# A change to a kernel

A Trainium2 kernel in raw Bass. Each change is traced through the code before it is run; then its result is given, and at the end why.

## The inputs

From the reference program:

~~~python
kernel_name = 'mk_conv_seq_d2_conv_nchw256_258f44'
~~~

The reference program's inputs, by name, type and shape:

~~~text
x: float32 [4, 256, 64, 64]
L0_conv_theta_w: float32 [128, 256]
L0_conv_theta_b: float32 [128]
L0_conv_phi_w: float32 [128, 256]
L0_conv_phi_b: float32 [128]
L0_conv_g_w: float32 [128, 256]
L0_conv_g_b: float32 [128]
L0_conv_w_w: float32 [256, 128]
L0_conv_w_b: float32 [256]
L0_conv_gamma: float32 [256]
L0_conv_beta: float32 [256]
L1_conv_theta_w: float32 [32, 256]
L1_conv_theta_b: float32 [32]
L1_conv_phi_w: float32 [32, 256]
L1_conv_phi_b: float32 [32]
L1_conv_g_w: float32 [128, 256]
L1_conv_g_b: float32 [128]
L1_conv_out_w: float32 [256, 128]
L1_conv_out_b: float32 [256]
L1_conv_gamma: float32 [1]
~~~

## The kernel

This version passes the check below. Parts that the changes do not touch are left out, as marked.

~~~python
from contextlib import ExitStack
import concourse.bass as bass
from concourse import mybir
F32 = mybir.dt.float32
F32R = mybir.dt.float32r
ALU = mybir.AluOpType
ACT = mybir.ActivationFunctionType
AX = mybir.AxisListType
P = 128
B, C, HW = 4, 256, 4096
W_IMG = 64
KT = C // P
CH = 512
NC = HW // CH
NP = B * NC
TL = CH // P
J = HW // 4
JC = J // P
D = C // 8
DV = C // 2
W1 = 2 * D + DV
PCH = CH // 4
NS = NP * TL
LEAD = 11
AHEAD = 2 * TL
LAG = 2
BN_EPS = 1e-5
EXP_LN_SET = 6
XRING = 8
XTR = 4
XSR = LEAD + 2
# ... lines 32 to 52 stand in the diff
        def sem(name):
            return ctx.enter_context(nc.semaphore(name))
        with nc.sbuf_tensor("first", [P, XSR * 2 * KT * CH], F32) as first:
            pass
        with nc.sbuf_tensor("first_r", [P, XSR * 2 * KT * CH], F32R) as first_r:
            pass
        xs = sb("xs", [P, XSR, 2, KT, CH], F32R)
        xt_in = first[:, 0:XRING * KT * CH].rearrange("p (s t c) -> p s t c", s=XRING, t=TL)
        xstage = sb("xstage", [P, 2, KT, CH])
        ef = sb("ef", [P, 2 * 2 * CH])
        expT = ef[:, :].rearrange("p (a j n) -> p a j n", a=2, j=2)
        ptf = sb("ptf", [P, 2 * 2 * 2 * CH], F32R)
        xT_half = [m.rearrange("p (a t h c) -> p a t h c", a=2, t=TL, h=2)
                   for m in (ptf[:, :], first_r[:, XRING * KT * CH:XRING * KT * CH + 2 * 2 * KT * CH])]
        pT = ptf[:, :].rearrange("p (a h j n) -> p a h j n", a=2, h=2, j=2)
        theta4 = sb("theta4", [P, TH4, CH], F32R)
        phi4 = sb("phi4", [P, 2, J], F32R)
        gpool = sb("gpool", [P, GPRING, PCH])
        graw = sb("graw", [P, PCH])
# ... lines 72 to 82 left out
        woh = sb("woh", [P, C], F32R)
        wol = sb("wol", [P, C], F32R)
        ident = sb("ident", [P, P])
        sm = sb("sm", [P, S_W])
        vc = sb("vc", [P, V_W])
        nmax = sb("nmax", [P, 2, TL])
        den = sb("den", [P, 2, TL])
        lnden = sb("lnden", [P, TL])
        shift = sb("shift", [P, TL])
        shift_r = sb("shift_r", [P, TL], F32R)
        shift2 = sb("shift2", [P, 2, TL])
        shiftT = sb("shiftT", [2 * TL, P])
        psum = ctx.enter_context(nc.psum_tensor("psum", [P, 8, 512], F32))
        B_E2, B_E1, B_O, B_TG, B_Y = 0, 2, 4, 5, 6
        scr_theta = nc.dram_tensor("scr_theta", [NP, 2 * D, CH], F32)
        scr_phi = nc.dram_tensor("scr_phi", [B, 2, D, J], F32)
        scr_shift = nc.dram_tensor("scr_shift", [NP, 2 * TL, P], F32)
        scr_w = nc.dram_tensor("scr_w", [2, P, W_SET], F32)
        xin = [sem(f"xin{i}") for i in range(XRING)]
        consts = sem("consts")
        tr_hi = sem("tr_hi")
        tr_lo = sem("tr_lo")
        acc_done = sem("acc_done")
# ... lines 106 to 111 stand in the diff
        mid_mm = sem("mid_mm")
        mid_ev = sem("mid_ev")
        chain = sem("chain")
        variance = sem("variance")
        root = sem("root")
        sw_ready = sem("sw_ready")
        su_mm = sem("su_mm")
        su_ev = sem("su_ev")
        bias_mm = sem("bias_mm")
        bias_ev = sem("bias_ev")
        w_mm = sem("w_mm")
        w_sum = sem("w_sum")
        w_hi = sem("w_hi")
        w_lo = sem("w_lo")
        w_saved = sem("w_saved")
        wx_back = sem("wx_back")
        wp_back = sem("wp_back")
        xst = [sem(f"xst{i}") for i in range(2)]
        xs_hi = sem("xs_hi")
# ... lines 131 to 159 left out
        sh_ev = sem("sh_ev")
        sh_saved = sem("sh_saved")
        sh_row = [sem(f"sh_row{i}") for i in range(TH4)]
        e2_mm = sem("e2_mm")
        ex2 = sem("ex2")
        pt_hi = sem("pt_hi")
        pt_lo = sem("pt_lo")
        pv_mm = sem("pv_mm")
        o_hi = sem("o_hi")
        o_lo = sem("o_lo")
        y_mm = sem("y_mm")
        y_ev = sem("y_ev")
        stored = sem("stored")
        x_v = x.rearrange("b (k p) n -> b p k n", p=P)
        xT_v = xT_in.rearrange("b (c p t) k -> b c p t k", c=NC, p=P)
        out_v = out.rearrange("b (k p) n -> b p k n", p=P)
        def mid(off, n):
            return first[:, off:off + n]
        def cst(off, n):
# ... lines 179 to 191 stand in the diff
        def s1_s(b):
            return mid(O_S1 + 512 * (b % 2), 512)
        def hl_s(b):
            return mid(O_HL + 512 * (b % 2), 512)
        def t32(b):
            return mid(O_T32 + KT * EW * (b % 2), KT * EW)
        def xT(n):
            return xT_half[n % XTR // 2][:, n % 2]
        def smc(off, n=1, parts=P):
            return sm[0:parts, off:off + n]
        def wmid(b, off, n):
# ... lines 203 to 211 stand in the diff
        def parts(p):
            if p < LEAD and p % 2 == 1:
                return oh[0:D], ol[0:D], oh[D:2 * D, 0:PCH], ol[D:2 * D, 0:PCH]
            return tph[0:D], tpl[0:D], phh[D:2 * D], phl[D:2 * D]
        def wait_saved(engine, p):
            if p >= 0:
                engine.wait_ge(tp_saved[p % 2], 64 * (p // 2 + 1))
        def last_with_parts(p):
            return p - 2 if p < LEAD else p - 1
        def theta_bank(p):
            return B_TG if p >= LEAD else B_O + p % 2
        def g_bank(p):
            return B_TG if p >= LEAD else B_Y
        def turned_g(p):
            return psum[:, B_TG if p >= NC else B_Y + 1, 0:P]
        def turned_shift(m):
            return psum[0:2 * TL, B_TG if m >= 1 else B_Y + 1, 0:P]
        def energy_banks(e):
            o = B_E2 if e < AHEAD - 1 and e % 2 == 1 else B_E1
            return psum[:, o:o + 2]
        block = ctx.enter_context(nc.Block())
        @block.sync
        def _(sp):
            for n in range(NP):
                b, c = divmod(n, NC)
                if n >= XRING:
# ... lines 238 to 241 left out
                    else:
                        sp.wait_ge(dacc, m // NC + 1)
                sp.dma_start(xt_in[:, n % XRING], xT_v[b, c]).then_inc(xin[n % XRING], 16)
                if n >= 2 and n - 2 < N_CONST:
                    sp.dma_start(*const_loads[n - 2]).then_inc(consts, 16)
# ... lines 247 to 260 left out
            def load_theta(m):
                if m >= TH4:
                    sp.wait_ge(e2_mm, TL * (m - TH4 + 1))
# ... lines 264 to 266 left out
            def load_phi(b):
                wait_saved(sp, NC * (b + 1) - 2)
                wait_saved(sp, NC * (b + 1) - 1)
                if b >= 2:
                    sp.wait_ge(e2_mm, TL * NC * (b - 1))
                for q in range(3):
                    sp.dma_start(phi4[D * q:D * (q + 1), b % 2].bitcast(F32), scr_phi[b, q // 2]).then_inc(ph4, 16)
            def row_shift(m):
                sp.wait_ge(sh_ev, m + 1)
                sp.dma_start(scr_shift[m], shiftT[:]).then_inc(sh_saved, 16)
                sp.wait_ge(sh_saved, 16 * (m + 1))
                sp.dma_start(theta4[3 * D:3 * D + 2, m % TH4].bitcast(F32),
                             scr_shift[m].rearrange("(h r) n -> h (r n)", h=2)).then_inc(sh_row[m % TH4], 16)
            load_x(0)
            load_x(1)
            for p in range(LEAD):
                load_x(p + 2)
                if p >= 1:
                    save_tp(p - 1)
                if p == NC:
# ... lines 287 to 293 stand in the diff
            save_tp(LEAD - 1)
            row_shift(0)
            for t in range(NP + 2):
                p = t + LEAD
                if t >= 2:
                    b, c = divmod(t - 2, NC)
                    sp.wait_ge(y_ev, KT * (t - 1))
                    sp.dma_start(out_v[b, :, :, c * CH:(c + 1) * CH], ostage[:]).then_inc(stored, 16)
                if p + 2 < NP:
                    load_x(p + 2)
                if t + 3 < NP:
                    load_theta(t + 3)
                for b in (2, 3):
                    if t == (0 if b == 2 else NC * (b - 1) - LEAD + 1):
                        sp.wait_ge(w_saved, 16)
                        sp.wait_ge(g_mm, NC * (b - 1))
                        sp.dma_start(wset[:, b % 2, W_X:W_SET].bitcast(F32), scr_w[b - 2, :, W_X:W_SET]).then_inc(wp_back, 16)
                    if t == NC * (b - 1) + 1:
# ... lines 312 to 321 left out
        def _(pool):
            nc.gpsimd.memset(smc(S_ONE), 1.0 / HW).then_inc(ones_set, 1)
# ... lines 324 to 326 left out
            for n in range(NP):
                b, c = divmod(n, NC)
                if c == 1:
# ... lines 330 to 333 left out
                    nc.gpsimd.tensor_tensor(acc(b), xt_in[:, (n - 1) % XRING], xt_in[:, n % XRING], ALU.add).then_inc(acc_done, 2)
                elif c in POOL_CHUNKS and c > 1:
                    pool.wait_ge(xin[n % XRING], 16 * (n // XRING + 1))
                    pool.wait_ge(acc_done, NC * b + (2 if c == 3 else c if c != 6 else 5))
                    nc.gpsimd.tensor_tensor(acc(b), acc(b), xt_in[:, n % XRING], ALU.add).then_inc(acc_done, 2 if c - 1 in DVE_CHUNKS else 1)
            def split_hi(p):
# ... lines 340 to 342 left out
                nc.gpsimd.tensor_scalar(xs[:, p % XSR, 0], xstage[:, p % 2], 1.0, 1.0, ALU.mult, ALU.mult).then_inc(xs_hi, 1)
            def split_lo(p):
                pool.wait_ge(xs_hi, p + 1)
                pool.wait_ge(xs_lo, p)
                nc.gpsimd.tensor_tensor(xs[:, p % XSR, 1], xstage[:, p % 2], xs[:, p % XSR, 0], ALU.subtract).then_inc(xs_lo, 1)
            def theta_hi(p):
                pool.wait_ge(th_sum, p + 1)
                wait_saved(pool, last_with_parts(p))
                nc.gpsimd.tensor_scalar(parts(p)[0], tp[0:D], 1.0, 1.0, ALU.mult, ALU.mult).then_inc(th_hi, 1)
            def theta_lo(p):
                pool.wait_ge(th_hi, p + 1)
                nc.gpsimd.tensor_tensor(parts(p)[1], tp[0:D], parts(p)[0], ALU.subtract).then_inc(th_lo, 1)
            def split_phi(p):
# ... lines 356 to 359 left out
                nc.gpsimd.tensor_scalar(parts(p)[2], phip[D:2 * D], 1.0, 1.0, ALU.mult, ALU.mult).then_inc(phi_hi, 1)
                pool.wait_ge(phi_hi, p + 1)
                nc.gpsimd.tensor_tensor(parts(p)[3], phip[D:2 * D], parts(p)[2], ALU.subtract).then_inc(phi_lo, 1)
                pool.wait_ge(phi_lo, p + 1)
            def bias_g(p):
# ... lines 365 to 368 left out
                nc.gpsimd.tensor_scalar(gpool[:, p % GPRING], graw[:], smc(S_BG + b), 0.0, ALU.add, ALU.add).then_inc(g_bias, 1)
            def probs_hi(s):
# ... lines 371 to 375 left out
                nc.gpsimd.tensor_scalar(pT[:, s % 2, 0], expT[:, s % 2], 1.0, 1.0, ALU.mult, ALU.mult).then_inc(pt_hi, 1)
            for p in range(LEAD):
# ... lines 378 to 380 left out
            split_hi(LEAD)
            split_lo(LEAD)
            for s in range(NS):
                t, q = divmod(s, TL)
                p = t + LEAD
# ... lines 386 to 396 left out
        def _(act):
            def gram_out(b):
                act.wait_ge(gram_mm, NC * (b + 1))
                if b >= 2:
                    act.wait_ge(mid_ev, STAGES * (b - 2) + 1)
                for m in range(KT):
                    ins = nc.scalar.activation(kk(hl_s(b))[:, m], psum[:, 4 + 2 * (b % 2) + m, 256:512], ACT.Copy, scale=1.0 / HW)
                ins.then_inc(gram_hl, 1)
            for n in range(NP):
# ... lines 406 to 408 left out
                nc.scalar.copy(xT(n)[:, :, 0], xt_in[:, n % XRING]).then_inc(tr_hi, 1)
                if n % NC == 0 and n > 0:
                    gram_out(n // NC - 1)
            gram_out(B - 1)
            def split_hi(p):
# ... lines 414 to 416 left out
                if p == 6:
                    act.wait_ge(w_lo, B)
# ... lines 419 to 424 left out
            def y_out(t, m):
# ... lines 426 to 429 left out
                nc.scalar.activation(ostage[:, m], psum[:, B_Y + m], ACT.Identity,
                                     bias=smc(S_FB + 2 * b + m)).then_inc(y_ev, 1)
            def theta_out(p):
# ... lines 433 to 439 left out
                nc.scalar.activation(tp[:], psum[0:2 * D, theta_bank(p)], ACT.Identity,
                                     bias=smc(S_BT + b, 1, 2 * D)).then_inc(th_sum if p < LEAD else th_half, 1)
# ... lines 442 to 444 left out
            def weight_hi(b):
                act.wait_ge(w_sum, b + 1)
                nc.scalar.copy(kk(wmid(b, W_TA, KT * P))[:, :, 0:2 * D], kk(t32(b))[:, :, XG:EW])
                nc.scalar.copy(kk(wmid(b, W_GH, KT * DV)), kk(t32(b))[:, :, C:XG])
                nc.scalar.copy(kk(wmid(b, W_XH, KT * C)), kk(t32(b))[:, :, 0:C]).then_inc(w_hi, 1)
            def exponent1(e):
                m, r = divmod(e, TL)
# ... lines 452 to 454 left out
                nc.scalar.activation(energy_banks(e), energy_banks(e), ACT.Exp, bias=nmax[:, m % 2, r:r + 1],
                                     accum_out=den[:, m % 2, r:r + 1]).then_inc(ex1, 1)
                if r == TL - 1:
# ... lines 458 to 461 left out
            def exponent2(s):
# ... lines 463 to 465 left out
                nc.scalar.activation(expT[:, s % 2], psum[:, B_E2:B_E2 + 2], ACT.Exp).then_inc(ex2, 1)
            def attn_hi(t):
                act.wait_ge(pv_mm, TL * (t + 1))
                if t >= 1:
                    act.wait_ge(y_mm, KT * t)
                else:
                    wait_saved(act, LEAD - 2)
                nc.scalar.copy(oh[:], psum[:, B_O]).then_inc(o_hi, 1)
            act.wait_ge(variance, 1)
            nc.scalar.activation(smc(S_RT, 2), smc(S_VAR, 2), ACT.Sqrt).then_inc(root, 1)
# ... lines 476 to 479 left out
            for p in range(LEAD):
                theta_out(p)
                theta_hi(p)
                if p + 2 < LEAD:
                    split_hi(p + 2)
                if 1 <= p < B:
# ... lines 486 to 490 left out
            for s in range(NS + LAG + 4):
                t, q = divmod(s, TL)
                p = t + LEAD
                if s < NS:
                    exponent2(s)
                if s + AHEAD - 1 < NS:
                    exponent1(s + AHEAD - 1)
                if q == 0 and 2 <= t <= NP + 1:
                    y_out(t - 2, 1)
                if q == 1 and 1 <= t <= NP:
                    attn_hi(t - 1)
                if q == 2 and p < NP:
                    theta_out(p)
                if q == 3 and 1 <= t <= NP:
                    y_out(t - 1, 0)
        @block.tensor
        def _(pe):
            def split_product(o, wh, wl, vh, vl, start, stop):
                nc.tensor.matmul(o, wh, vh, start=start, stop=False)
                nc.tensor.matmul(o, wl, vh, start=False, stop=False)
                return nc.tensor.matmul(o, wh, vl, start=False, stop=stop)
            def gram(n):
                b, c = divmod(n, NC)
                pe.wait_ge(tr_lo, n + 1)
# ... lines 515 to 576 stand in the diff
            pe.wait_ge(sw_ready, 1)
            for m in range(KT):
                nc.tensor.transpose(psum[:, B_E1, m * P:(m + 1) * P], sw_s[:, m], ident[:])
            for m in range(KT):
                ins = nc.tensor.matmul(psum[:, B_E1, C:EW], sw_s[:, m], ew_s[:, m, C:EW], start=(m == 0), stop=(m == KT - 1))
            ins.then_inc(su_mm, 1)
            def bias_product():
                d_v = smc(S_D, 2 * B).rearrange("p (b m) -> p b m", m=2)
                for m in range(KT):
                    nc.tensor.matmul(psum[0:2 * D, B_Y, 0:B], ew_s[:, m, XG:EW], d_v[:, :, m], start=(m == 0), stop=(m == KT - 1))
                for m in range(KT):
                    ins = nc.tensor.matmul(psum[:, B_Y, B:2 * B], ew_s[:, m, C:XG], d_v[:, :, m], start=(m == 0), stop=(m == KT - 1))
                ins.then_inc(bias_mm, 1)
            def weight_product(b):
                if b == 0:
                    pe.wait_ge(su_ev, 1)
                else:
                    pe.wait_ge(w_sum, b)
                for m in range(KT):
                    ins = nc.tensor.matmul(psum[:, B_E1 + m, 0:EW], v_s(b)[:, m * P:(m + 1) * P], su_s, start=True, stop=True)
                ins.then_inc(w_mm, 1)
            def project_theta(p, shifts=0):
# ... lines 599 to 605 left out
                if p >= LEAD:
                    pe.wait_ge(sh_ev, shifts)
                elif p >= 2:
                    pe.wait_ge(th_sum, p - 1)
                o, w, x = psum[:, theta_bank(p)], wset[:, b % 2], xs[:, p % XSR]
                for k in range(KT):
                    if p < LEAD:
# ... lines 613 to 618 left out
            def project_g(p):
                b = p // NC
                if p >= LEAD:
                    pe.wait_ge(th_sum, p + 1)
                elif p >= 1:
# ... lines 624 to 626 left out
                o, w, x = psum[:, g_bank(p)], wset[:, b % 2], xs[:, p % XSR]
# ... lines 628 to 631 left out
            def turn_g(p, gs, shifts):
# ... lines 633 to 639 left out
                nc.tensor.transpose(turned_g(p), gpool[:, p % GPRING], ident[:]).then_inc(gt_mm, 1)
            def turn_shift(m, turned, gs):
# ... lines 642 to 647 left out
                nc.tensor.transpose(turned_shift(m), shift2[:].rearrange("p h r -> p (h r)"), ident[:]).then_inc(sh_mm, 1)
            def energies1(e):
                m, r = divmod(e, TL)
# ... lines 651 to 657 left out
                elif e >= 2:
                    pe.wait_ge(ex1, e - 1)
                else:
                    pe.wait_ge(w_sum, B)
# ... lines 662 to 665 left out
            def energies2(s):
                t, q = divmod(s, TL)
# ... lines 668 to 672 left out
                else:
                    pe.wait_ge(one_rows, 1)
                    pe.wait_ge(ex1, AHEAD - 2)
                    pe.wait_ge(th_sum, LEAD)
                    pe.wait_ge(g_raw, LEAD)
                for jj in range(2):
                    ins = nc.tensor.matmul(psum[:, B_E2 + jj], phi4[0:3 * D + 2, b % 2, (2 * q + jj) * P:(2 * q + jj + 1) * P],
                                           theta4[0:3 * D + 2, t % TH4], start=True, stop=True)
                ins.then_inc(e2_mm, 1)
            def attend(s):
                t, q = divmod(s, TL)
# ... lines 684 to 690 left out
                for jj in range(2):
                    ins = split_product(psum[:, B_O], gT[:, b % 2, 0, 2 * q + jj], gT[:, b % 2, 1, 2 * q + jj],
                                        pT[:, s % 2, 0, jj], pT[:, s % 2, 1, jj],
                                        q == 0 and jj == 0, q == TL - 1 and jj == 1)
                ins.then_inc(pv_mm, 1)
            def x1_part(t, m):
# ... lines 697 to 705 left out
                for k in range(KT):
                    cols = slice(k * C + m * P, k * C + (m + 1) * P)
                    ins = split_product(psum[:, B_Y + m], w[:, W_XH:W_XL][:, cols], w[:, W_XL:W_GH][:, cols],
                                        x[:, 0, k], x[:, 1, k], k == 0, False)
                ins.then_inc(xp_mm, 1)
            def convolve(t, m):
# ... lines 712 to 714 left out
                split_product(psum[:, B_Y + m], woh[:, m * P:(m + 1) * P], wol[:, m * P:(m + 1) * P], oh[:], ol[:],
# ... lines 716 to 718 left out
            for p in range(LEAD):
# ... lines 720 to 723 left out
                if 1 <= p < B:
                    weight_product(p)
            for e in range(AHEAD):
                energies1(e)
                if e == TL + 2:
                    turn_shift(0, NC, 0)
            for s in range(NS + LAG + 3):
                t, q = divmod(s, TL)
                p = t + LEAD
# ... lines 733 to 740 left out
                if LAG <= s < NS + LAG:
                    attend(s - LAG)
                if q == 0 and 1 <= t and t + NC - 1 < NP:
                    turn_g(t + NC - 1, min(p, NP), t + 1)
                if q == 1 and t + 1 < NP:
                    turn_shift(t + 1, min(t + NC, NP), min(p, NP))
                if q == 2 and 1 <= t <= NP:
                    convolve(t - 1, 0)
                if q == 3 and p < NP:
                    project_g(p)
                if s + AHEAD < NS:
                    energies1(s + AHEAD)
        @block.vector
        def _(dve):
            tt, ts, stt, cp = nc.vector.tensor_tensor, nc.vector.tensor_scalar, nc.vector.scalar_tensor_tensor, nc.vector.tensor_copy
            steps = [0]
            def then(ins):
                steps[0] += 1
                ins.then_inc(chain, 1)
# ... lines 760 to 768 stand in the diff
                if b >= 1:
                    dve.wait_ge(mid_mm, STAGES * (b - 1) + 1)
                nc.vector.tensor_reduce(tsum_s, acc(b).rearrange("p t c -> p c t"), AX.X, ALU.add).then_inc(tsum, 1)
            def image_result(b, stage):
# ... lines 773 to 824 stand in the diff
                return sm[:, off:off + 2 * B].rearrange("p (b m) -> p b m", m=2)[:, :, m]
            def all_images(off):
# ... lines 827 to 843 stand in the diff
            then(nc.vector.tensor_reduce(smc(S_VAR, 2), smc(S_DEV, 8).rearrange("p (b m) -> p m b", m=2), AX.X, ALU.add))
            ts(smc(S_VAR, 2), smc(S_VAR, 2), 1.0 / B, BN_EPS, ALU.mult, ALU.add).then_inc(variance, 1)
            dve.wait_ge(root, 1)
            v, r, h = smc(S_VAR, 2), smc(S_S, 2), smc(S_DEV, 2)
            then(nc.vector.reciprocal(r, smc(S_RT, 2)))
            then(tt(h, r, r, ALU.mult))
            then(tt(h, h, v, ALU.mult))
            then(ts(h, h, -0.5, 1.5, ALU.mult, ALU.add))
            then(tt(r, r, h, ALU.mult))
            then(tt(r, r, vc[:, V_GAM:V_GAM + 2], ALU.mult))
# ... lines 854 to 860 stand in the diff
            ins.then_inc(sw_ready, 1)
            dve.wait_ge(sw_ready, 1)
            then(ts(smc(S_GB, 2), vc[:, V_BO:V_BO + 2], vc[:, V_G:V_G + 1], None, ALU.mult))
            for m in range(KT):
                ts(per_image(S_FB, m), per_image(S_D, m), smc(S_GB + m), None, ALU.add)
            dve.wait_ge(su_mm, 1)
            cp(su_s, psum[:, B_E1, 0:EW]).then_inc(su_ev, 1)
            def weight_sum(b):
                dve.wait_ge(w_mm, b + 1)
                tt(t32(b).rearrange("p (k n) -> p k n", k=KT), psum[:, B_E1:B_E1 + 2, 0:EW], ew_s, ALU.add).then_inc(w_sum, 1)
            def weight_lo(b):
                dve.wait_ge(w_hi, b + 1)
                ta, tb = kk(wmid(b, W_TA, KT * P)), kk(wmid(b, W_TB, KT * P))
                ts(tb[:, :, 0:2 * D], kk(ident[:]), 0.0, None, ALU.mult)
                cp(tb[:, :, 2 * D:4 * D], kk(t32(b))[:, :, XG:EW])
                tt(ta[:, :, 2 * D:4 * D], kk(t32(b))[:, :, XG:EW], ta[:, :, 0:2 * D], ALU.subtract)
                tt(kk(wmid(b, W_GL, KT * DV)), kk(t32(b))[:, :, C:XG], kk(wmid(b, W_GH, KT * DV)), ALU.subtract)
                tt(kk(wmid(b, W_XL, KT * C)), kk(t32(b))[:, :, 0:C], kk(wmid(b, W_XH, KT * C)), ALU.subtract).then_inc(w_lo, 1)
            def split_x(p):
                dve.wait_ge(xs_hi, p + 1)
                tt(xs[:, p % XSR, 1], xstage[:, p % 2], xs[:, p % XSR, 0], ALU.subtract).then_inc(xs_lo, 1)
# ... lines 882 to 885 left out
            ts(smc(S_BT, B, 2 * D), psum[0:2 * D, B_Y, 0:B], vc[0:2 * D, V_BTP:V_BTP + 1], None, ALU.add)
            ts(smc(S_BG, B), psum[:, B_Y, B:2 * B], vc[:, V_BG:V_BG + 1], None, ALU.add).then_inc(bias_ev, 1)
            then(ts(mid(O_GWO, C), wo_s, vc[:, V_G:V_G + 1], None, ALU.mult))
            then(cp(woh[:], mid(O_GWO, C)))
            tt(wol[:], mid(O_GWO, C), woh[:], ALU.subtract).then_inc(wo_done, 1)
            def theta_sum(p):
                dve.wait_ge(th_half, p - LEAD + 1)
                tt(tp[:], psum[2 * D:4 * D, theta_bank(p)], tp[:], ALU.add).then_inc(th_sum, 1)
            def phi_out(p):
                dve.wait_ge(th_sum, p + 1)
                if p >= 1:
                    dve.wait_ge(phi_lo, p)
                    if p >= LEAD:
                        wait_saved(dve, last_with_parts(p))
                nc.vector.tensor_reduce(phip[D:2 * D].rearrange("p (r c) -> p r c", c=W_IMG // 2),
                                        tp[D:2 * D].rearrange("p (r i c j) -> p r c i j", i=2, j=2, c=W_IMG // 2),
                                        AX.XY, ALU.max).then_inc(phi_pool, 1)
                if p < LEAD:
                    return
                dve.wait_ge(phi_pool, p + 1)
                cp(phh[D:2 * D], phip[D:2 * D]).then_inc(phi_hi, 1)
                dve.wait_ge(phi_hi, p + 1)
                tt(phl[D:2 * D], phip[D:2 * D], phh[D:2 * D], ALU.subtract).then_inc(phi_lo, 1)
            def pool_g(p):
# ... lines 910 to 912 left out
                nc.vector.tensor_reduce(graw[:].rearrange("p (r c) -> p r c", c=W_IMG // 2),
                                        psum[:, g_bank(p)].rearrange("p (r i c j) -> p r c i j", i=2, j=2, c=W_IMG // 2),
                                        AX.XY, ALU.max).then_inc(g_raw, 1)
            def split_g(p):
                b, c = divmod(p, NC)
                dve.wait_ge(gt_mm, p + 1)
                if b >= 2:
                    dve.wait_ge(pv_mm, TL * NC * (b - 1))
                if p >= NC:
                    cp(gT[:, b % 2, 0, c], turned_g(p)).then_inc(gt_hi, 1)
                dve.wait_ge(gt_hi, p + 1)
                tt(gT[:, b % 2, 1, c], turned_g(p), gT[:, b % 2, 0, c], ALU.subtract).then_inc(gt_lo, 1)
            def row_max(e):
                m, r = divmod(e, TL)
                dve.wait_ge(e1_mm, e + 1)
                if m >= 2 and r == 0:
                    dve.wait_ge(ex1, TL * (m - 1))
                    dve.wait_ge(sh_all, m - 1)
                nc.vector.tensor_reduce(nmax[:, m % 2, r:r + 1], energy_banks(e), AX.XY, ALU.max, negate=True).then_inc(mx, 1)
            def make_shift(m):
                dve.wait_ge(ln_done, m + 1)
                tt(shift[:], nmax[:, m % 2], lnden[:], ALU.subtract).then_inc(sh_all, 1)
                dve.wait_ge(sh_all, m + 1)
                cp(shift_r[:], shift[:]).then_inc(sh_hi, 1)
# ... lines 937 to 939 left out
                cp(shift2[:, 0], shift_r[:])
                tt(shift2[:, 1], shift[:], shift_r[:], ALU.subtract).then_inc(sh_two, 1)
            def shift_out(m):
# ... lines 943 to 945 left out
                cp(shiftT[:], turned_shift(m)).then_inc(sh_ev, 1)
            def probs_lo(s):
                dve.wait_ge(pt_hi, s + 1)
                tt(pT[:, s % 2, 1], expT[:, s % 2], pT[:, s % 2, 0], ALU.subtract).then_inc(pt_lo, 1)
            def attn_lo(t):
                dve.wait_ge(o_hi, t + 1)
                tt(ol[:], psum[:, B_O], oh[:], ALU.subtract).then_inc(o_lo, 1)
            for p in range(LEAD):
                if p + 1 < LEAD:
# ... lines 955 to 957 left out
                if 1 <= p < B:
# ... lines 959 to 961 left out
                if 1 <= p < B:
                    weight_lo(p)
            for e in range(AHEAD - 1):
                row_max(e)
                if e == TL + 1:
                    make_shift(0)
            shift_out(0)
            for s in range(NS + LAG + 2):
                t, q = divmod(s, TL)
                p = t + LEAD
# ... lines 972 to 987 left out
                if q == 2 and 1 <= t and p - 1 < NP:
                    phi_out(p - 1)
def kernel(**inputs):
    import numpy as np
    import concourse.bacc as bacc
    from concourse.bass_utils import run_bass_kernel_spmd
    def a(name):
        return np.asarray(inputs[name])
    def tiles(w):
        return np.ascontiguousarray(w.reshape(KT, P, -1).transpose(1, 0, 2).reshape(P, -1))
    def col(v):
        return tiles(v.reshape(-1, 1)) if v.size == C else v.reshape(-1, 1)
    xin = a("x").reshape(B, C, HW)
    f = xin.dtype
    btp = np.zeros((P, 1), f)
    btp[0:D, 0] = a("L1_conv_theta_b")
    btp[D:2 * D, 0] = a("L1_conv_phi_b")
    w1T = np.concatenate([a("L1_conv_g_w"), a("L1_conv_theta_w"), a("L1_conv_phi_w")]).T
# ... lines 1006 to 1021 stand in the diff
    }
    nc = bacc.Bacc("TRN2", target_bir_lowering=False, num_devices=1)
    args = [nc.dram_tensor("in_" + n, v.shape, mybir.dt.from_np(v.dtype), kind="ExternalInput").ap() for n, v in arrays.items()]
    out = nc.dram_tensor("out_y", (B, C, HW), F32, kind="ExternalOutput").ap()
    nonlocal_then_attention(nc, *args, out)
    r = run_bass_kernel_spmd(nc, [{"in_" + n: np.ascontiguousarray(v) for n, v in arrays.items()}], core_ids=[0])
    return r.results[0]["out_y"].reshape(B, C, 64, 64)
~~~

## The check

Each version is built for the chip and then run in the instruction-level simulator with its race detector on. The run must end, and the outputs must be finite and agree with the reference within bounds. A version can fail by a data race, a semaphore race, a deadlock, NaN or inf, wrong values, a read of memory that it has not written, or a refusal by the build. The simulator fills memory that was never written with NaN and refuses most reads of bytes that still belong to an earlier tile.

## Change 1, to the kernel above

~~~diff
--- before.py
+++ after.py
@@ -32,21 +32,37 @@
 GPRING = 4
 TH4 = 4
 O_ACC, O_DACC, O_TSUM, O_S1, O_HL = 12288, 14336, 15360, 15616, 16640
-O_E, O_T1, O_GB, O_MN, O_VT, O_EVT, O_F, O_MREP, O_CST = \
-    17664, 18176, 18432, 18560, 18688, 18944, 19200, 19328, 19584
+C2 = C + 4
+O_E = O_HL + 1024
+O_T1 = O_E + KT * C2
+O_VT = O_T1 + C
+O_VE = O_VT + C
+O_A = O_VE + C2
+O_GB = O_A + KT * C
+O_Q = O_GB + P
+O_R = O_Q + KT * C2
+O_JUNK = O_R + C2
+O_CST = O_JUNK + KT * C
 O_T32, O_GWO = 12288, 14336
-O_WPG, O_WT, O_WTT, O_WWT, O_WW, O_EW, O_WO, O_BGB, O_END = \
-    [O_CST + o for o in (0, 512, 768, 1024, 1280, 1536, 2432, 2688, 2816)]
-O_V, O_SU, O_SW, O_JUNK = 0, 1040, 1488, 1744
+O_WP = O_CST
+O_WG = O_WP + C
+O_WTB = O_WG + C
+O_WWT = O_WTB + C2
+O_WW = O_WWT + C
+O_EW = O_WW + C
+O_WO = O_EW + KT * (C + W1)
+O_BGB = O_WO + C
+O_END = O_BGB + P
+O_V, O_SU, O_SW = 0, B * C2, B * C2 + C + W1
 EW = C + W1
 XG = C + DV
 W_XH, W_XL, W_GH, W_GL, W_TA, W_TB, W_SET = 0, KT * C, 2 * KT * C, 2 * KT * C + KT * DV, 2 * KT * XG, 2 * KT * XG + KT * P, 2 * KT * XG + 2 * KT * P
 W_X = W_GH
-S_M, S_TB, S_Q, S_CW, S_WB, S_CB, S_MU, S_DEV, S_VAR, S_S, S_D, S_FB, S_BT, S_BG, S_GB, S_RT, S_AM, S_ONE, S_W = \
-    0, 8, 16, 24, 40, 48, 56, 58, 66, 68, 70, 78, 86, 90, 94, 96, 98, 106, 107
-V_BT, V_WB, V_GAM, V_BETA, V_BO, V_BTP, V_BG, V_G, V_BP, V_W = 0, 1, 3, 5, 7, 9, 10, 11, 12, 13
-STAGES = 7
-def nonlocal_then_attention(nc, xT_in, x, wpgT, wt, wtT, wwT, ww, ew, woT, bgB, cols, eye, out):
+S_M, S_Q, S_CW, S_U, S_MU, S_DEV, S_VAR, S_S, S_D, S_FB, S_BT, S_BG, S_GB, S_RT, S_AM, S_ONE, S_W = \
+    0, 8, 16, 32, 40, 42, 50, 52, 54, 62, 70, 74, 78, 80, 82, 90, 91
+V_WB, V_GAM, V_BETA, V_BO, V_BTP, V_BG, V_G, V_BP, V_W = 0, 2, 4, 6, 8, 9, 10, 11, 12
+STAGES = 5
+def nonlocal_then_attention(nc, xT_in, x, wp, wgT, wtb, wwT, ww, ew, woT, bgB, cols, eye, out):
     with ExitStack() as ctx:
         def sb(name, shape, dt=F32):
             return ctx.enter_context(nc.sbuf_tensor(name, shape, dt))
@@ -106,6 +122,8 @@
         dacc = sem("dacc")
         tsum = sem("tsum")
         ones_set = sem("ones_set")
+        q_mm = sem("q_mm")
+        q_ev = sem("q_ev")
         gram_mm = sem("gram_mm")
         gram_hl = sem("gram_hl")
         gram_ev = sem("gram_ev")
@@ -179,13 +197,14 @@
             return first[:, off:off + n]
         def kk(ap):
             return ap.rearrange("p (k n) -> p k n", k=KT)
-        wpg_s, wtT_s, ww_s, ew_s = kk(cst(O_WPG, 512)), kk(cst(O_WTT, 256)), kk(cst(O_WW, 256)), kk(cst(O_EW, KT * EW))
-        wt_s, wwT_s, wo_s, bgB_s = cst(O_WT, 256), cst(O_WWT, 256), cst(O_WO, 256), cst(O_BGB, P)
-        e_s, t1_s, vt_s, evt_s, mrep_s = (kk(mid(o, n)) for o, n in ((O_E, 512), (O_T1, 256), (O_VT, 256), (O_EVT, 256), (O_MREP, 256)))
-        gb_s, mn_s, f_s, tsum_s = mid(O_GB, P), mid(O_MN, P), mid(O_F, P), mid(O_TSUM, C)
+        wgT_s, ww_s, ew_s = kk(cst(O_WG, C)), kk(cst(O_WW, C)), kk(cst(O_EW, KT * EW))
+        wp_s, wtb_s, wwT_s, wo_s, bgB_s = cst(O_WP, C), cst(O_WTB, C + 1), cst(O_WWT, C), cst(O_WO, C), cst(O_BGB, P)
+        e_s, q_s = kk(mid(O_E, KT * C2)), kk(mid(O_Q, KT * C2))
+        t1_s, vt_s, a_s = kk(mid(O_T1, C)), kk(mid(O_VT, C)), kk(mid(O_A, KT * C))
+        ve_s, gb_s, r_s, tsum_s = mid(O_VE, C + 2), first[0:1, O_GB:O_GB + P], first[0:1, O_R:O_R + C + 1], mid(O_TSUM, C)
         su_s, sw_s = ef[:, O_SU:O_SU + EW], kk(ef[:, O_SW:O_SW + C])
         def v_s(b):
-            return ef[:, O_V + 260 * b:O_V + 260 * b + C + 2]
+            return ef[:, O_V + C2 * b:O_V + C2 * b + C + 1]
         def acc(b):
             return mid(O_ACC + 1024 * (b % 2), 1024).rearrange("p (t c) -> p t c", t=TL)
         dacc_s = mid(O_DACC, 1024).rearrange("p (t c) -> p t c", t=TL)
@@ -203,9 +222,8 @@
             if b < 2:
                 return wset[:, b, off:off + n]
             return ptf[:, (b - 2) * W_SET + off:(b - 2) * W_SET + off + n]
-        const_loads = ((ident[:], eye), (vc[:], cols), (cst(O_WPG, 512), wpgT), (cst(O_WTT, 256), wtT), (cst(O_BGB, P), bgB),
-                       (cst(O_WT, 256), wt), (cst(O_WWT, 256), wwT), (cst(O_WW, 256), ww), (cst(O_EW, KT * EW), ew),
-                       (cst(O_WO, 256), woT))
+        const_loads = ((ident[:], eye), (vc[:], cols), (cst(O_WP, C), wp), (wtb_s, wtb), (cst(O_WG, C), wgT), (cst(O_BGB, P), bgB),
+                       (cst(O_WWT, C), wwT), (cst(O_WW, C), ww), (cst(O_EW, KT * EW), ew), (cst(O_WO, C), woT))
         N_CONST = len(const_loads)
         POOL_CHUNKS = (0, 1, 3, 4, 6, 7)
         DVE_CHUNKS = (2, 5)
@@ -287,7 +305,7 @@
                     load_phi(0)
                     for m in range(3):
                         load_theta(m)
-                if p == 6:
+                if p == LEAD - 1:
                     sp.wait_ge(w_lo, B)
                     sp.dma_start(scr_w.rearrange("a p n -> p a n"),
                                  ptf[:, 0:2 * W_SET].bitcast(F32).rearrange("p (a n) -> p a n", a=2)).then_inc(w_saved, 16)
@@ -515,62 +533,64 @@
                 if c == 0 and b >= 2:
                     pe.wait_ge(gram_ev, b - 1)
                 for t in range(TL):
+                    hl = xT(n)[:, t].rearrange("p h c -> p (h c)")
                     for m in range(KT):
-                        ins = nc.tensor.matmul(psum[:, 4 + 2 * (b % 2) + m], xT(n)[:, t, 0, m * P:(m + 1) * P],
-                                               xT(n)[:, t], start=(c == 0 and t == 0), stop=(c == NC - 1 and t == TL - 1))
+                        ins = nc.tensor.matmul(psum[:, 4 + 2 * (b % 2) + m, m * P:2 * C], hl[:, m * P:(m + 1) * P],
+                                               hl[:, m * P:2 * C], start=(c == 0 and t == 0), stop=(c == NC - 1 and t == TL - 1))
                 ins.then_inc(gram_mm, 1)
             def image_product(b, stage):
                 i = STAGES * b + stage
                 o, o2 = psum[:, 2 * (i % 2)], psum[:, 2 * (i % 2) + 1]
                 if i == 0:
-                    pe.wait_ge(consts, 16 * N_CONST)
                     pe.wait_ge(ones_set, 1)
+                    pe.wait_ge(q_ev, 1)
                 else:
                     pe.wait_ge(mid_ev, i)
                 if stage == 0:
+                    pe.wait_ge(gram_hl, b + 1)
+                    hl, s1 = kk(hl_s(b)), kk(s1_s(b))
+                    for m, k in ((0, 0), (0, 1), (1, 1)):
+                        nc.tensor.transpose(o2[:, m * C + k * P:m * C + (k + 1) * P], hl[:, k, m * P:(m + 1) * P], ident[:])
+                    pe.wait_ge(gram_ev, b + 1)
+                    nc.tensor.transpose(o2[:, C:C + P], s1[:, 0, P:2 * P], ident[:])
                     pe.wait_ge(tsum, b + 1)
-                    pe.wait_ge(gram_ev, b + 1)
                     for k in range(KT):
-                        nc.tensor.matmul(o[:, k:k + 1], tsum_s[:, k * P:(k + 1) * P], smc(S_ONE), start=True, stop=True)
-                    hl = kk(hl_s(b))
-                    for m in range(KT):
-                        for k in range(KT):
-                            ins = nc.tensor.transpose(o2[:, m * C + k * P:m * C + (k + 1) * P], hl[:, k, m * P:(m + 1) * P], ident[:])
+                        ins = nc.tensor.matmul(o[:, k:k + 1], tsum_s[:, k * P:(k + 1) * P], smc(S_ONE), start=True, stop=True)
                 elif stage == 1:
                     for m in range(KT):
                         for k in range(KT):
-                            nc.tensor.matmul(o[:, m * P:(m + 1) * P], e_s[:, k, m * P:(m + 1) * P], wpg_s[:, k, P:2 * P],
+                            nc.tensor.matmul(o[:, m * P:(m + 1) * P], e_s[:, k, m * P:(m + 1) * P], wgT_s[:, k],
                                              start=(k == 0), stop=(k == KT - 1))
                     for k in range(KT):
-                        nc.tensor.matmul(o[:, C:C + P], mrep_s[:, k], wpg_s[:, k, P:2 * P], start=(k == 0), stop=(k == KT - 1))
-                    for k in range(KT):
-                        ins = nc.tensor.matmul(o2[:, 0:1], wtT_s[:, k], smc(S_M + 2 * b + k), start=(k == 0), stop=(k == KT - 1))
+                        ins = nc.tensor.matmul(o2[0:1, 0:P], smc(S_M + 2 * b + k), wgT_s[:, k], start=(k == 0), stop=(k == KT - 1))
                 elif stage == 2:
                     for k in range(KT):
-                        ins = nc.tensor.matmul(o[:, 0:P], wpg_s[:, k, 0:P], t1_s[:, k], start=(k == 0), stop=(k == KT - 1))
-                elif stage == 3:
-                    for m in range(KT):
-                        nc.tensor.matmul(o[:, m * P:(m + 1) * P], wt_s[:, m * P:(m + 1) * P], mn_s, start=True, stop=True)
-                    nc.tensor.matmul(o2[:, 0:C], mn_s, wt_s, start=True, stop=True)
-                    ins = nc.tensor.matmul(o2[:, C:C + 2], mn_s, smc(S_TB + 2 * b, 2), start=True, stop=True)
-                elif stage == 4:
+                        nc.tensor.matmul(o[:, 0:C + 1], t1_s[:, k], q_s[:, k, 0:C + 1], start=(k == 0), stop=False)
+                    nc.tensor.matmul(o[:, 0:C + 1], gb_s, r_s, start=False, stop=True)
                     for m in range(KT):
                         for k in range(KT):
-                            nc.tensor.matmul(o[:, m * P:(m + 1) * P], e_s[:, k, m * P:(m + 1) * P], vt_s[:, k],
-                                             start=(k == 0), stop=(k == KT - 1))
+                            nc.tensor.matmul(o2[:, m * P:(m + 1) * P], q_s[:, k, m * P:(m + 1) * P], t1_s[:, k], start=(k == 0), stop=False)
+                        ins = nc.tensor.matmul(o2[:, m * P:(m + 1) * P], r_s[:, m * P:(m + 1) * P], gb_s, start=False, stop=True)
+                elif stage == 3:
+                    for k in range(KT):
+                        nc.tensor.matmul(o[:, 0:C + 1], vt_s[:, k], e_s[:, k, 0:C + 1], start=(k == 0), stop=(k == KT - 1))
                     for m in range(KT):
-                        ins = nc.tensor.matmul(o2[:, 2 * m:2 * m + 2], wwT_s[:, m * P:(m + 1) * P], v_s(b)[:, C:C + 2], start=True, stop=True)
-                elif stage == 5:
-                    for k in range(KT):
-                        ins = nc.tensor.matmul(o[:, 0:P], vt_s[:, k], evt_s[:, k], start=(k == 0), stop=(k == KT - 1))
+                        ins = nc.tensor.matmul(o2[:, m * C:(m + 1) * C], wwT_s[:, m * P:(m + 1) * P], v_s(b)[:, 0:C], start=True, stop=True)
                 else:
-                    for m in range(KT):
-                        ins = nc.tensor.matmul(o[:, m * P:(m + 1) * P], wwT_s[:, m * P:(m + 1) * P], f_s, start=True, stop=True)
+                    for m, bank in ((0, o), (1, o2)):
+                        ins = nc.tensor.matmul(bank[:, 0:C + 2], wwT_s[:, m * P:(m + 1) * P], ve_s, start=True, stop=True)
                 ins.then_inc(mid_mm, 1)
+            def theta_phi_product():
+                pe.wait_ge(consts, 16 * N_CONST)
+                for m in range(KT):
+                    nc.tensor.matmul(psum[:, m, 0:C + 1], wp_s[:, m * P:(m + 1) * P], wtb_s, start=True, stop=True)
+                nc.tensor.matmul(psum[0:1, 2, 0:C + 1], vc[:, V_BP:V_BP + 1], wtb_s, start=True, stop=True).then_inc(q_mm, 1)
             for n in range(NP):
                 gram(n)
                 b, c = divmod(n, NC)
-                if b >= 1 and c >= 1:
+                if n == NC:
+                    theta_phi_product()
+                if b >= 1 and 1 <= c <= STAGES:
                     image_product(b - 1, c - 1)
             for stage in range(STAGES):
                 image_product(B - 1, stage)
@@ -760,9 +780,10 @@
                 dve.wait_ge(chain, steps[0])
             def gram_sum(b):
                 dve.wait_ge(gram_hl, b + 1)
-                for m in range(KT):
-                    ins = stt(kk(s1_s(b))[:, m], psum[:, 4 + 2 * (b % 2) + m, 0:256], 1.0 / HW, kk(hl_s(b))[:, m], ALU.mult, ALU.add)
-                ins.then_inc(gram_ev, 1)
+                s1, hl, o = kk(s1_s(b)), kk(hl_s(b)), psum[:, 4 + 2 * (b % 2):6 + 2 * (b % 2)]
+                stt(s1[:, 0], o[:, 0, 0:C], 1.0 / HW, hl[:, 0], ALU.mult, ALU.add)
+                stt(s1[:, 1, P:C], o[:, 1, P:C], 1.0 / HW, hl[:, 1, P:C], ALU.mult, ALU.add)
+                cp(s1[:, 1, 0:P], hl[:, 1, 0:P]).then_inc(gram_ev, 1)
             def pixel_sum(b):
                 dve.wait_ge(acc_done, NC * (b + 1))
                 then(tt(acc(b), acc(b), dacc_s, ALU.add))
@@ -773,52 +794,47 @@
                 i = STAGES * b + stage
                 o, o2 = psum[:, 2 * (i % 2)], psum[:, 2 * (i % 2) + 1]
                 dve.wait_ge(mid_mm, i + 1)
-                if i == 0:
-                    dve.wait_ge(consts, 16 * N_CONST)
                 if stage == 0:
-                    then(cp(smc(S_M + 2 * b, 2), o[:, 0:2]))
-                    for k in range(KT):
-                        ts(mrep_s[:, k], ident[:], 0.0, smc(S_M + 2 * b + k), ALU.mult, ALU.add)
-                    ins = tt(mid(O_E, 512), o2, s1_s(b), ALU.add)
+                    cp(e_s[:, :, C], o[:, 0:2])
+                    cp(smc(S_M + 2 * b, 2), o[:, 0:2])
+                    ins = tt(e_s[:, :, 0:C], kk(o2), kk(s1_s(b)), ALU.add)
                 elif stage == 1:
                     for m in range(KT):
                         stt(t1_s[:, m], bgB_s, smc(S_M + 2 * b + m), o[:, m * P:(m + 1) * P], ALU.mult, ALU.add)
-                    tt(gb_s, o[:, C:C + P], bgB_s, ALU.add)
-                    cp(smc(S_TB + 2 * b), vc[:, V_BT:V_BT + 1])
-                    ins = tt(smc(S_TB + 2 * b + 1), o2[:, 0:1], vc[:, V_BT:V_BT + 1], ALU.add)
+                    ins = tt(gb_s, o2[0:1, 0:P], bgB_s[0:1], ALU.add)
                 elif stage == 2:
-                    ins = stt(mn_s, gb_s, vc[:, V_BP:V_BP + 1], o[:, 0:P], ALU.mult, ALU.add)
+                    cp(mid(O_VT, C), o2[:, 0:C])
+                    ins = cp(v_s(b), o[:, 0:C + 1])
                 elif stage == 3:
-                    cp(mid(O_VT, 256), o[:, 0:C])
-                    ins = cp(v_s(b), o2[:, 0:C + 2])
-                elif stage == 4:
-                    cp(mid(O_EVT, 256), o[:, 0:C])
-                    ins = cp(smc(S_CW + 4 * b, 4), o2[:, 0:4])
-                elif stage == 5:
-                    ins = cp(f_s, o[:, 0:P])
+                    cp(ve_s[:, 0:C + 1], o[:, 0:C + 1])
+                    cp(ve_s[:, C + 1:C + 2], v_s(b)[:, C:C + 1])
+                    ins = cp(mid(O_A, KT * C), o2)
                 else:
-                    for m in range(KT):
-                        ins = nc.vector.tensor_tensor_reduce(out=ef[:, O_JUNK + m * P:O_JUNK + (m + 1) * P], in0=o[:, m * P:(m + 1) * P],
-                                                             in1=ww_s[:, m], scale=1.0, scalar=0.0, op0=ALU.mult, op1=ALU.add,
-                                                             accum_out=smc(S_Q + 2 * b + m))
+                    for m, bank in ((0, o), (1, o2)):
+                        col = S_CW + 4 * b + 2 * m
+                        cp(smc(col), bank[:, C:C + 1])
+                        ts(smc(col + 1), bank[:, C + 1:C + 2], vc[:, V_WB + m:V_WB + m + 1], None, ALU.add)
+                        ins = nc.vector.tensor_tensor_reduce(out=mid(O_JUNK + m * C, C), in0=bank[:, 0:C], in1=a_s[:, m], scale=1.0,
+                                                             scalar=0.0, op0=ALU.mult, op1=ALU.add, accum_out=smc(S_Q + 2 * b + m))
                 ins.then_inc(mid_ev, 1)
             for n in range(NP):
                 b, c = divmod(n, NC)
                 dve.wait_ge(tr_hi, n + 1)
                 tt(xT(n)[:, :, 1], xt_in[:, n % XRING], xT(n)[:, :, 0], ALU.subtract).then_inc(tr_lo, 1)
+                if n == NC:
+                    dve.wait_ge(q_mm, 1)
+                    cp(q_s[:, :, 0:C + 1], psum[:, 0:2, 0:C + 1])
+                    cp(r_s, psum[0:1, 2, 0:C + 1]).then_inc(q_ev, 1)
                 if b >= 1 and c == 0:
-                    if b >= 2:
-                        image_result(b - 2, STAGES - 1)
                     gram_sum(b - 1)
                     pixel_sum(b - 1)
-                if b >= 1 and c >= 2:
+                if b >= 1 and 2 <= c <= STAGES + 1:
                     image_result(b - 1, c - 2)
                 if c == DVE_CHUNKS[1]:
                     m = n - DVE_CHUNKS[1] + DVE_CHUNKS[0]
                     tt(dacc_s, xt_in[:, m % XRING], xt_in[:, n % XRING], ALU.add).then_inc(dacc, 1)
-            image_result(B - 2, STAGES - 1)
+            pixel_sum(B - 1)
             gram_sum(B - 1)
-            pixel_sum(B - 1)
             for stage in range(STAGES):
                 image_result(B - 1, stage)
             def per_image(off, m):
@@ -827,17 +843,13 @@
                 return smc(off, 2 * B).rearrange("p (b m) -> p b m", m=2)
             cw = smc(S_CW, 4 * B).rearrange("p (b m j) -> p b m j", m=2, j=2)
             dve.wait_ge(mid_ev, STAGES * B)
-            tt(all_images(S_AM), cw[:, :, :, 1], cw[:, :, :, 0], ALU.subtract)
+            tt(all_images(S_U), cw[:, :, :, 0], cw[:, :, :, 1], ALU.add)
+            then(tt(all_images(S_AM), cw[:, :, :, 0], cw[:, :, :, 0], ALU.mult))
+            nc.vector.tensor_reduce(smc(S_MU, 2), smc(S_U, 8).rearrange("p (b m) -> p m b", m=2), AX.X, ALU.add)
+            then(tt(smc(S_Q, 8), smc(S_Q, 8), smc(S_AM, 8), ALU.subtract))
+            then(ts(smc(S_MU, 2), smc(S_MU, 2), 1.0 / B, None, ALU.mult))
             for m in range(KT):
-                ts(per_image(S_WB, m), cw[:, :, m, 1], vc[:, V_WB + m:V_WB + m + 1], None, ALU.add)
-                ins = ts(per_image(S_CB, m), cw[:, :, m, 0], vc[:, V_WB + m:V_WB + m + 1], None, ALU.add)
-            then(ins)
-            nc.vector.tensor_reduce(smc(S_MU, 2), smc(S_WB, 8).rearrange("p (b m) -> p m b", m=2), AX.X, ALU.add)
-            then(tt(smc(S_AM, 8), smc(S_AM, 8), smc(S_AM, 8), ALU.mult))
-            ts(smc(S_MU, 2), smc(S_MU, 2), 1.0 / B, None, ALU.mult)
-            then(tt(smc(S_Q, 8), smc(S_Q, 8), smc(S_AM, 8), ALU.subtract))
-            for m in range(KT):
-                ins = ts(per_image(S_DEV, m), per_image(S_WB, m), smc(S_MU + m), None, ALU.subtract)
+                ins = ts(per_image(S_DEV, m), per_image(S_U, m), smc(S_MU + m), None, ALU.subtract)
             then(ins)
             then(tt(smc(S_DEV, 8), smc(S_DEV, 8), smc(S_DEV, 8), ALU.mult))
             then(tt(smc(S_DEV, 8), smc(S_DEV, 8), smc(S_Q, 8), ALU.add))
@@ -854,7 +866,7 @@
             for m in range(KT):
                 ts(sw_s[:, m], ww_s[:, m], smc(S_S + m), None, ALU.mult)
             for m in range(KT):
-                ins = ts(per_image(S_D, m), per_image(S_CB, m), smc(S_MU + m), smc(S_S + m), ALU.subtract, ALU.mult)
+                ins = ts(per_image(S_D, m), cw[:, :, m, 1], smc(S_MU + m), smc(S_S + m), ALU.subtract, ALU.mult)
             then(ins)
             for m in range(KT):
                 ins = ts(per_image(S_D, m), per_image(S_D, m), vc[:, V_BETA + m:V_BETA + m + 1], None, ALU.add)
@@ -1006,16 +1018,16 @@
     arrays = {
         "xT": np.ascontiguousarray(xin.transpose(0, 2, 1)),
         "x": xin,
-        "wpgT": tiles(np.concatenate([a("L0_conv_phi_w"), a("L0_conv_g_w")]).T),
-        "wt": a("L0_conv_theta_w"),
-        "wtT": tiles(a("L0_conv_theta_w").T),
+        "wp": a("L0_conv_phi_w"),
+        "wgT": tiles(a("L0_conv_g_w").T),
+        "wtb": np.concatenate([a("L0_conv_theta_w"), a("L0_conv_theta_b").reshape(-1, 1)], 1),
         "wwT": np.ascontiguousarray(a("L0_conv_w_w").T),
         "ww": tiles(a("L0_conv_w_w")),
         "ew": tiles(np.concatenate([np.eye(C, dtype=f), w1T], 1)),
         "woT": np.ascontiguousarray(a("L1_conv_out_w").T),
         "bgB": np.repeat(a("L0_conv_g_b").reshape(1, P), P, 0),
         "cols": np.ascontiguousarray(np.concatenate(
-            [col(a("L0_conv_theta_b")), col(a("L0_conv_w_b")), col(a("L0_conv_gamma")), col(a("L0_conv_beta")),
+            [col(a("L0_conv_w_b")), col(a("L0_conv_gamma")), col(a("L0_conv_beta")),
              col(a("L1_conv_out_b")), btp, col(a("L1_conv_g_b")), np.repeat(a("L1_conv_gamma").reshape(1, 1), P, 0),
              col(a("L0_conv_phi_b"))], 1)),
         "eye": np.eye(P, dtype=f),
~~~

### Trace

1. The hunks in order.
 - Offsets: O_E to O_END are rebuilt with C2 = 260; S_ and V_ columns are renumbered; STAGES goes 7 to 5; the argument list changes.
 - Semaphores q_mm and q_ev are added.
 - Views: wgT_s, wp_s, wtb_s, q_s, a_s, ve_s, gb_s and r_s (one partition), v_s pitch C2.
 - const_loads is reordered, still ten entries.
 - The sync queue's scr_w save moves from p == 6 to p == LEAD-1 = 10.
 - PE: gram computes only the upper part; image_product has five stages; theta_phi_product is new, in banks 0 to 2.
 - DVE: gram_sum, image_result, the q copy, the tail order, the statistics and S_D change.
 - Host arrays: wp, wgT, wtb, and cols without theta_b.

2. Layout. O_HL = 16640 and two images of 512 end at 17664 = O_E. O_T1 = 17664+520 = 18184, O_VT = 18440, O_VE = 18696, O_A = 18956, O_GB = 19468, O_Q = 19596, O_R = 20116, O_JUNK = 20376, O_CST = 20888. Constants: O_WP 20888, O_WG 21144, O_WTB 21400, O_WWT 21660, O_WW 21916, O_EW 22172, O_WO 22172+2·(256+W1). W1 = 64+128 = 192, EW = 448, so O_WO = 23068, O_BGB = 23324, O_END = 23452. `first` has XSR·2·KT·CH = 13·2048 = 26624 columns. xt_in takes 0 to 8191 and xT_half[1] takes 8192 to 12287; O_ACC is 12288. Nothing overlaps, and the end is inside.

3. ef holds 2048 columns. O_V = 0 with four images of 260 gives 1040; O_SU = 1040, O_SW = 1040+448 = 1488, end 1744. v_s(b) spans 257 of 260. The junk left ef for `first`. These fit.

4. Does the later split of x into xs overwrite constants still in use? xs slot p covers 2048p to 2048p+2047 if xs aliases `first`, the two `with` blocks having released it. Old constants lay at 19584 to 22400, in slots 9 and 10; new ones at 20888 to 23452 reach slots 10 and 11. Slot 11 (22528 to 24575) is written by split_hi(LEAD) on Pool, whose waits are left out (lines 340 to 342). It now holds part of ew_s (22172 to 23067), wo_s and bgB_s. Readers include weight_sum(b), which reads ew_s, bias_product, which reads it too, and the making of O_GWO from wo_s. Pool queue order: the loop for p in range(LEAD) precedes split_hi(11), with split_phi(p) waiting for th_sum through phi_pool, which comes after theta projection. The first projection needs weights of image 0 only; projections p >= 8 need image 1. The Pool step split_phi(10) follows theta_out(10) on ACT, which stands after weight_hi(b) for b = 1..3 if those sit in the `1 <= p < B` branch; weight_hi(3) waits w_sum >= 4, so every ew_s read by weight_sum is over. wo_s: DVE computes GWO before its p loop, and phi_out(0) follows it in order. bias_product is consumed before as well. Slot 11 is therefore written after those reads, if Pool's loop contains split_phi; that call is in the left-out lines 378 to 380, and its wait for phi_pool is the chain.

5. Slots 9 and 10: ACT's split_hi(p+2) at p = 7 and 8 writes their first halves, DVE's split_x the second ones. Slot 10 (20480 to 22527) holds the first 356 columns of ew_s; weight_sum(3) falls at p = 3 on DVE and the ACT reads follow. Slot 9 (18432 to 20479) holds intermediates that die with the statistics. a_s, ve_s and the junk are finished by then. The order closes. t32 (12288 to 14079) and O_GWO (14336) are unchanged in slots 6 and 7; p + 2 == 6 waits w_lo >= B through `if p == 6`, kept.

6. scr_w save at p == 10. Its reader waits `sp.wait_ge(w_saved, 16)` at t = 0, later in the same queue. ptf then holds the weights of images 2 and 3 longer; the next writer of ptf is probs_hi's pT, whose waits are left out. `wset[:, b % 2, W_X:W_SET]` is loaded from scr_w and gated by w_saved. Could moving it later deadlock? It waits w_lo >= 4, reached at DVE p = 3. The save at p = 10 follows load_x(12) and save_tp(9), both independent of w_saved unless ptf's reuse waits for it. wx_back's load sits in the left-out lines; theta for p >= 8 uses b = 1, in wset directly, and b = 2 begins at p = 16. No cycle appears in the printed lines.

7. const_loads are issued at n = 2..11, ten of them, N_CONST = 10. theta_phi_product waits consts >= 160 after gram(8). gram(8) needs chunk 8 only; load n = 11 waits for slot 3 to be read for chunk 3, done by gram 3's producers and the accumulators. Chunk n - XRING = 3 is freed by ACT, DVE and Pool at n = 3, so consts complete without gram(9). DVE at n = 8 waits q_mm after finishing tr_lo 9; dacc for chunk 5 was issued at n = 5. Pool does not wait on DVE at n = 8. ACT tr_hi runs ahead by XTR = 4. No cycle.

8. vc and wtb are covered by that wait on PE. DVE reads bgB_s, vc and ww_s after mid_mm, which PE raises after consts; transitive order holds. DVE copies q from banks 0, 1 and r from bank 2; PE's first image_product(0,0) waits q_ev = 1. Banks 4 to 7 hold grams, so there is no conflict. Shape check: `cp(q_s[:, :, 0:C + 1], psum[:, 0:2, 0:C + 1])` is [128,2,257] on both sides. r_s is one partition.

9. gram: m = 0 writes columns 0:512, m = 1 writes 128:512 of its bank. hl columns are hi 0:256, lo 256:512, so stationary is hi block m. gram_out reads 256:512: all written for m = 1. gram_sum for m = 1 reads 128:256 only, and copies hl into s1[:,1,0:128]. E = S + HLᵀ + HL: block (1,0) of S comes from the transpose of block (0,1).

10. Stage 0. The first transposes fill o2[0:128] = HL00ᵀ, o2[128:256] = HL10ᵀ from hl[:,1,0:128], o2[384:512] = HL11ᵀ. The last fills o2[256:384] with s1[0,128:256]ᵀ = (S01+HL01)ᵀ. Then E10 = (S01+HL01)ᵀ + HL10 and E01 = S01 + HL01 + HL10ᵀ: symmetric, and correct. s1 is read after gram_ev; all 512 columns of bank o2 are written. `start` flags are absent for transposes, which act as independent writes, and o holds the means in columns 0, 1.

11. Does PE's read of gram_hl-made data order with gram_ev? DVE's gram_sum posts gram_ev on its last instruction in FIFO order. The later ACT write of hl for b+2 waits mid_ev `STAGES*b+1`, after stage 0 of image b. Fine.

12. tsum: DVE issues gram_sum then pixel_sum for b < 3, and pixel_sum first at the tail; PE waits gram_hl, gram_ev, tsum. pixel_sum(3) waits acc_done 32 and mid_mm 5·2+1 = 11, image 2 stage 0, issued at n = 25. DVE results of image 2, stages 0 to 4, come at n = 26..30 (c 2..6); products at c = 1..5. At image switches, product (1,0) at n = 17 waits mid_ev 5, from result (0,4) at n = 14. No cycle. tr_lo waits only ACT.

13. PSUM banks: i % 2 alternates 0/1 and 2/3; product i waits mid_ev i, so results are serialised. Stage 1: o2[0:1, 0:128] has stationary smc [128,1], one output row. gb_s adds bgB_s[0:1], [1,128].

14. Stage 2 mathematics: theta_phi Q = Wpᵀ[Wt | bt], r = bpᵀ[Wt | bt]. V = T1ᵀ Q + gb ⊗ r with K = 1 matmul: [1,128] stationary, [1,257] moving. T1 = E Wgᵀ + m bg, so V[g,c] is right; gb = Wg m + bg. o2: start at m, accumulated over k, closed by K = 1. Groups for m = 0, 1 are in the same bank sequentially, disjoint columns, so clearing bits leaves finished data intact. vt_s is t1·Q transposed, [c,g].

15. Stage 3: Ve = vtᵀ E with column C = V m, from e_s column C (the mean). a = wwᵀ-product with V, two halves in o2 columns 0:512: full. DVE: ve_s columns 0 to 256, then column 257 = V's bias column. `cp(ve_s[:, C + 1:C + 2], v_s(b)[:, C:C + 1])` reads v_s from stage 2, an older instruction with mid_ev/mid_mm between; ve_s is C+2 = 258 columns in a 260 slot.

16. Stage 4: bank columns = W·V·E, W·V·m, W·bias; Q = Σ (WVE)·(WV). `cw[...,0]` = WVm, `[...,1]` = bias + w_b. U = sum of both, the mean; variance per image is Q - (WVm)². S_D uses cw1 - mu: sound. S_CW is 16..31, pitch 4 per image, S_U 32..39, contiguous. S_MU is 40.

17. Same-engine hazards in the statistics. The first tt writes U without `then`; the next `then(tt(AM...))` increments chain, and the wait follows it; FIFO completion covers U. The MU reduce, then Q-AM with `then`, then MU scale with `then`, then DEV. Q - AM reads AM after the earlier wait. DEV squared, then + Q. Each is ordered. In stage 4 the tensor_tensor_reduce writes the shared junk area separately per m; across images mid_mm intervenes. In stage 0, `tt` reads PSUM and SBUF, one PSUM input, legal; in stage 1, gb_s likewise.

18. wtb_s: const_loads put wtb [128,257] into it; cst returns a slice of `first`. V columns: w_b 0-1, gamma 2-3, beta 4-5, bo 6-7, btp 8, bg 9, g 10, bp 11, width 12; the host order matches. The host wtb is (128,257), wp (128,256), wgT tiles [128,256]. The kernel call order matches the arrays order.

19. Riskiest access: slot 11 constants against split_hi(LEAD), closed by Pool's loop order after the phi_pool waits; second, s1 moving under stage 0's transpose, closed by `pe.wait_ge(gram_ev, b + 1)`. Nothing traced fails on the printed lines; the forecast is a pass, with the left-out waits of split_hi as the remaining doubt.

Verdict before the run: it passes the check (chance of passing: 71 in 100).

### Result

The version failed with a data race.

~~~text
RaceCondition: Single-core race (core 0)
READ(first) without proper synchronization with prior op WRITE(first) which is DVE instruction #100, but this READ is only synchronized with DVE instructions through #99.
Prior Instruction I-6789 : DVE TensorTensor out=[dt.float32@first_set+14336:[[26624, 128], [1, 1024]]] in=[dt.float32@first_set+2048:[[26624, 128], [1, 1024]], dt.float32@first_set+5120:[[26624, 128], [1, 1024]]] op=AluOpType.add  update:S[dacc]++1
Current Instruction I-6802 : DVE TensorTensor wait:S[acc_done]>=32 out=[dt.float32@first_set+13312:[[26624, 128], [1, 1024]]] in=[dt.float32@first_set+13312:[[26624, 128], [1, 1024]], dt.float32@first_set+14336:[[26624, 128], [1, 1024]]] op=AluOpType.add  update:S[chain]++1
~~~

## Trying a fix

The prior instruction, I-6789, is DVE instruction #100: it writes `dacc_s` at column 14336 from ring slots 2 and 5 and raises `dacc`. I-6802 is the first add of `pixel_sum(B - 1)`. It waits only for `acc_done` >= 32, which orders DVE through #99. DVE queue order does not make #100's write visible. Before the change, the tail ran `gram_sum(B - 1)` first. Its `gram_hl` wait follows `gram_mm` and the `tr_lo` increments of chunks 30 and 31, both after the `dacc` write of chunk 29. The change moved `pixel_sum(B - 1)` ahead of that wait. The add needs #100's completion: image `b` raises `dacc` to `b + 1`. Waiting inside `pixel_sum` supplies this for every caller and keeps the new tail order; the three other calls still follow `gram_sum`.

~~~diff
--- before.py
+++ after.py
@@ -786,4 +786,5 @@
                 cp(s1[:, 1, 0:P], hl[:, 1, 0:P]).then_inc(gram_ev, 1)
             def pixel_sum(b):
+                dve.wait_ge(dacc, b + 1)
                 dve.wait_ge(acc_done, NC * (b + 1))
                 then(tt(acc(b), acc(b), dacc_s, ALU.add))
~~~

The wait counts the increment attached to the racing write, so the add sees all of `dacc_s`. It cannot deadlock: DVE issues increment `b + 1` at chunk 5 of image `b`, before any call for that image, and the next increment follows the wait. No space changes. The statistics appear ordered through `chain`. The remaining risk is a fault not yet reached, chiefly constants in `xs` slot 11 against `split_hi(LEAD)`, or the later `scr_w` save. Chance of passing: 82 in 100.

The patched version passed the check.

The pass confirms that waiting for `dacc` closes the reported race and that no deadlock or later failure shows in the check; the patched version was not run on a chip. It cures the missing order and keeps the new tail. For images 0 to 2 the wait is redundant. "which orders DVE through #99" misreads `acc_done`, a Pool count; that cover likely comes from `image_result(2, 4)`'s `mid_mm` wait.

## Why change 1 failed

The rule comes from the message: a DVE read needs a wait that proves the earlier DVE write complete, or an explicit drain between the two.

At least two waits gave that proof before the change. One was `gram_hl` in `gram_sum(B - 1)`. With seven stages, `image_result(B - 2, STAGES - 1)` was another, since its product followed `gram(31)`. With five, that image's last product is issued at n = 29 and waits for `mid_ev` 14, which DVE posts just before the `dacc_s` write.

The checker alone probably objects: the Trainium skill's VectorE page measured stale same-engine reads, but one intervening DVE op removed them, and several stand here. It calls DRAIN no fence; this pair was not run on a chip.

The trace in hindsight. Step 12 went wrong. It recorded "pixel_sum first at the tail" and then tested only for a cycle, with the counts `acc_done` 32 and `mid_mm` 11. It never asked which wait shows that `dacc_s` had been written. `mid_mm` 11 comes after that read and belongs to a product issued at n = 25, before the write at n = 29, so it could not have helped. Following the removed order backwards, from `gram_hl` to `gram_mm` to `tr_lo` 32, would have shown what the swap took away.

The hunk was listed in step 1 as "the tail order", yet no later step traced its reads against earlier DVE writes. Step 17 checked same-engine hazards in the statistics and within the stages, but not here. Step 19 therefore ranked the wrong accesses as riskiest. The layout sums in steps 2 and 3 recount correctly, and the patched version leaves them untouched.

To carry over. When a change swaps two blocks on one engine or removes stages, find which wait proved each earlier write by that same engine complete before its read; a wait in the block that used to come first may have been the only proof.
